# A change to a kernel

A Trainium2 kernel in raw Bass. Each change is traced through the code before it is run; then its result is given, and at the end why.

## The inputs

From the reference program:

~~~python
kernel_name = 'mk_adaln_d1_jaxref_r4_19ba95'
~~~

The reference program's inputs, by name, type and shape:

~~~text
L0_attn_u: float32 [2, 2048, 512]
L0_attn_W_in: float32 [2320, 512]
L0_attn_W_conv: float32 [1280, 1, 4]
L0_attn_b_conv: float32 [1280]
L0_attn_dt_bias: float32 [16]
L0_attn_A_log: float32 [16]
L0_attn_Dp: float32 [16]
L0_attn_norm_w: float32 [1024]
L0_attn_W_out: float32 [512, 1024]
L0_ffn_wq_gate: int32 [1408, 512]
L0_ffn_s_gate: float32 [1408]
L0_ffn_wq_up: int32 [1408, 512]
L0_ffn_s_up: float32 [1408]
L0_ffn_wq_down: int32 [512, 1408]
L0_ffn_s_down: float32 [512]
L0_c: float32 [2, 512]
L0_wmod: float32 [512, 3072]
~~~

## The kernel

This version passes the check below. Parts that the changes do not touch are left out, as marked.

~~~python
from contextlib import ExitStack
import concourse.bass as bass
from concourse import mybir
F32 = mybir.dt.float32
FR = mybir.dt.float32r
I32 = mybir.dt.int32
ALU = mybir.AluOpType
ACT = mybir.ActivationFunctionType
AX_X = mybir.AxisListType.X
P = 128
# ... lines 11 to 17 stand in the diff
    return n - 1
def after(n):
    return n + 1
def wait(eng, sem, n, per, c):
    v = count(n, per, c)
    if v > 0:
        eng.wait_ge(sem, v)
# ... lines 25 to 28 left out
def spread_gate(nc, dve, out, cols, done):
    nc.vector.tensor_copy(out, cols.unsqueeze(2).broadcast_to([P, out.shape[1], P])).then_inc(done, 1)
class Setup:
    ROWS = 3
    def __init__(self, nc, T, A, sem):
        self.nc, self.T, self.A = nc, T, A
        KD = T.D // P
        Z, X0 = T.DI - T.ZQ, T.DI + T.H
        self.c_in, self.param_in, self.row_in, self.wout_in = (
            sem(s) for s in ("c_in", "param_in", "row_in", "wout_in"))
        self.mod_in = [[sem(f"mod_in{s}_{half}") for half in range(2)] for s in range(6)]
        self.silu_c_done, self.mod_done, self.mod_read, self.cols_done, self.cols_read = (
            sem(s) for s in ("silu_c_done", "mod_done", "mod_read", "cols_done", "cols_read"))
# ... lines 42 to 44 left out
        self.win_high, self.win_low, self.const_step = sem("win_high"), sem("win_low"), sem("const_step")
# ... lines 46 to 65 left out
        T, A = self.T, self.A
# ... lines 67 to 76 left out
    def sync(self, sp, load_x):
        nc, T, A = self.nc, self.T, self.A
        KH = T.DI // P // 2
# ... lines 80 to 107 left out
    def gpsimd(self, pool, rstd):
        nc, T, A = self.nc, self.T, self.A
        step = self.const_step
        nc.gpsimd.memset(A.ident[:], 0.0).then_inc(step, 1)
        nc.gpsimd.memset(A.triu[:], 1.0).then_inc(step, 1)
        nc.gpsimd.memset(T.neg_half[:], -0.5).then_inc(step, 1)
        nc.gpsimd.memset(A.ones[:], 1.0).then_inc(step, 1)
        pool.wait_ge(step, 4)
        nc.gpsimd.affine_select(out=A.ident[:], in_=A.ident[:], compare_op=ALU.not_equal, fill=1.0,
# ... lines 117 to 123 stand in the diff
        pool.wait_ge(self.win_low, 2)
        nc.gpsimd.memset(A.raw[:, :, 0:3], 0.0).then_inc(step, 1)
        for b in range(2):
            pool.wait_ge(self.win_low, 4 + b)
            nc.gpsimd.memset(A.S[b][:], 0.0).then_inc(step, 1)
# ... lines 129 to 134 left out
        A = self.A
# ... lines 136 to 145 left out
        nc, A = self.nc, self.A
# ... lines 147 to 162 left out
        A = self.A
# ... lines 164 to 167 left out
    def wout_scale(self, act):
        A, KH = self.A, len(self.wo_stage)
# ... lines 170 to 174 left out
        A = self.A
# ... lines 176 to 181 left out
        nc, T, A = self.nc, self.T, self.A
# ... lines 183 to 198 left out
        nc, A = self.nc, self.A
# ... lines 200 to 223 left out
        T, A = self.T, self.A
# ... lines 225 to 235 left out
    def section(self, pe, s):
        KD = self.T.D // P
# ... lines 238 to 246 left out
        A = self.A
# ... lines 248 to 257 left out
        T, A = self.T, self.A
# ... lines 259 to 266 left out
        A = self.A
# ... lines 268 to 274 left out
def mixer_stage(nc, T, A, ff, ctx):
    D, DI, H, HD = T.D, T.DI, T.H, T.HD
    KD, KI = D // P, DI // P
    KH = KI // 2
    MX = T.CD // P
    SC, NC = T.SC, T.SC // P
    N = 2 * T.S // SC
    HH = H // 2
    W = HH * HD
    SP_STEPS = 17
    T_USES, A_USES = 12, 18
    X0 = DI + H
    ZQ = T.ZQ
    Z = DI - ZQ
# ... lines 289 to 295 stand in the diff
    a_filled, a_emptied = sem("a_filled"), sem("a_emptied")
    t_filled, t_emptied = sem("t_filled"), sem("t_emptied")
# ... lines 298 to 305 stand in the diff
    rstd_step, XD_done, y_summed, gate_z, gated, rs_step, out_step = (
        sem(s) for s in ("rstd_step", "XD_done", "y_summed", "gate_z", "gated", "rs_step", "out_step"))
# ... lines 308 to 324 left out
    def a_wait(eng, sem_, n, key, back):
        r, off = a_slot(n, key)
        wait(eng, sem_, n, A_USES, off + r + back)
        return accs[r % 2] if n != N else state
# ... lines 329 to 347 left out
    NWQ = T.wq.shape[0] // P
    EXTRA = (6, 11)
    assert NWQ == 2 * N + 1
    def wq_chunk(n, s):
        return 2 * n + s + sum(n >= e for e in EXTRA)
# ... lines 353 to 359 left out
    def _(sp):
# ... lines 361 to 370 left out
                    .then_inc(x_in[c], 16)
        def prologue():
# ... lines 373 to 379 stand in the diff
            q = wq_chunk(n, s)
            wait(sp, widened, q, 1, 1)
            sp.dma_start(wq_rows(T.wf, q), A.wst[:]).then_inc(wq_out, 16)
# ... lines 383 to 439 left out
    def _(pool):
# ... lines 441 to 477 left out
        def turn(n, b):
            u = before(n)
            own, bef, nxt = has_own(n), has_before(n), has_next(n)
# ... lines 481 to 493 left out
    def _(act):
        def evac_ln(n, b, turn_n):
            for j in range(2):
# ... lines 497 to 499 left out
                for q in range(2):
                    k = 2 * j + q
                    last = nc.scalar.activation(h32[:, k, :], ps[:, q * SC:(q + 1) * SC], ACT.Identity,
                                                bias=T.modc[:, 2 * (n == N), k, b:b + 1],
                                                scale=T.modc[:, 2 * (n == N) + 1, k, b:b + 1])
                last.then_inc(t_emptied, 1)
        def widen(n, s):
# ... lines 507 to 512 stand in the diff
        def widen_second(n):
            if n != N - 1:
                widen(n, 1)
        def evac_tile(n, b, m):
            ps = a_wait(act, a_filled, n, ("m", m), 1)
            wait(act, tail_step, n, 2, 0)
            wait(act, yoff_done, before(n), 2 * NC, 0)
            nc.scalar.activation(A.raw[:, m, 3:3 + SC], ps[:, 0:SC], ACT.Copy)
# ... lines 521 to 527 stand in the diff
            ps = a_wait(act, a_filled, n, ("z", j), 1)
# ... lines 529 to 531 left out
            nc.scalar.activation(A.siluz[:, c, f * W:e], ps[:, 0:e - f * W], ACT.Silu).then_inc(a_emptied, 1)
        def evac_zdt(n, b, c):
            ps = a_wait(act, a_filled, n, ("zdt", c), 1)
            if c == 0:
                wait(act, gated, before(n), NC, 0)
                wait(act, softplus_step, before(n), SP_STEPS, 0)
            nc.scalar.activation(A.zdt[b][:, c, :], ps[:, 0:ZQ + H], ACT.Copy).then_inc(a_emptied, 1)
        def silu_q(n, b):
            a_wait(act, a_emptied, n, ("zdt", 1), 1)
# ... lines 541 to 589 left out
        def first():
# ... lines 591 to 619 left out
            silu_z(n, 0)
# ... lines 621 to 626 stand in the diff
            silu_tile(n, b, 6)
# ... lines 628 to 637 left out
            exp_decay(n, 0, 0)
# ... lines 639 to 644 stand in the diff
            if bef:
                evac_x(n, u, 0)
            if own:
# ... lines 648 to 652 left out
            if bef:
# ... lines 654 to 659 stand in the diff
            if bef:
                evac_x(n, u, 1)
            if own:
                evac_tile(n, b, 4)
            if bef:
# ... lines 665 to 671 stand in the diff
                evac_tile(n, b, 6)
# ... lines 673 to 675 left out
            if own:
# ... lines 677 to 680 left out
            if bef:
# ... lines 682 to 687 stand in the diff
                square(u, 1)
                evac_g(n, u, 1)
            if own:
# ... lines 691 to 698 left out
            if own:
# ... lines 700 to 705 left out
            if own:
# ... lines 707 to 712 stand in the diff
            evac_x(n, u, 0)
# ... lines 714 to 735 left out
    def _(dve):
        def stats(n, c):
            wait(dve, x_in[c], n, 16, 16)
            wait(dve, rstd_step, n, 2 * NC, 2 * c + 2 - 2 * NC)
            wait(dve, normed, before(n), NC, c + 1)
            wait(dve, stats_step, n, 2 * NC, 2 * c + 2 - 2 * NC)
            nc.vector.bn_stats(A.bst[c][:], A.xl[c][:]).then_inc(stats_step, 1)
            wait(dve, stats_step, n, 2 * NC, 2 * c + 1)
            nc.vector.bn_aggr(A.mv[c][:], A.bst[c][:]).then_inc(stats_step, 1)
        def norm(n, turn_n, c):
            wait(dve, rstd_step, n, 2 * NC, 2 * c + 2)
            nc.vector.tensor_scalar(A.xl[c][:], A.xl[c][:], A.mv[c][:, 0:1], A.rstd[:, c:c + 1],
                                    ALU.subtract, ALU.mult).then_inc(normed, 1)
        def split_h(n, turn_n, c):
            t_wait(dve, t_emptied, turn_n, ("ln", 1), 1)
            if turn_n != -1:
                a_wait(dve, a_filled, turn_n, ("z", 3), 1)
            wait(dve, split, n, 2 * NC, 2 * c)
            s = slice(c * P, (c + 1) * P)
            h = h32[:, :, s]
            nc.vector.tensor_copy(A.hThi[:, :, s], h).then_inc(split, 1)
# ... lines 757 to 773 stand in the diff
        sp0, sp1, sp2, sp3, sp4, sp5 = A.sp
        def dt_first(n, b):
            a_wait(dve, a_emptied, n, ("zdt", 1), 1)
            wait(dve, softplus_step, n, SP_STEPS, 0)
            nc.vector.tensor_tensor(sp0[:], A.zdt[b][:, :, ZQ:ZQ + H],
                                    A.dtb[:].unsqueeze(1).broadcast_to([P, NC, H]), ALU.add) \
                .then_inc(softplus_step, 1)
# ... lines 781 to 805 stand in the diff
            wait(dve, cs_out, n, 16, 0)
            wait(dve, diff_done, n, 2 * NC, 0)
            nc.vector.tensor_copy(A.s3[:, 0:2 * NC * H], small[:, 0:2 * NC * H]).then_inc(sums_step, 1)
            wait(dve, sums_step, n, 3, 1)
            nc.vector.tensor_tensor(A.s3[:, 2 * NC * H:3 * NC * H], A.s3[:, NC * H:2 * NC * H],
                                    A.s3[:, 0:NC * H], ALU.subtract).then_inc(sums_step, 1)
            nc.vector.tensor_copy(A.csT[:], small[0:NC * H, 2 * P:3 * P]).then_inc(sums_step, 1)
        def diff(u, c, f):
            if f == 0:
                wait(dve, cs_in[c], u, 16, 16)
                wait(dve, sums_step, u, 3, 3)
# ... lines 817 to 820 left out
        def mask_G(u):
            wait(dve, G_done, u, 1, 1)
            wait(dve, M_done, u, 2 * NC, 0)
            nc.vector.tensor_tensor(A.Gm[:], small[:, 0:NC * P].rearrange("p (c l) -> p c l", c=NC),
                                    A.triu[:].unsqueeze(1).broadcast_to([P, NC, P]), ALU.mult).then_inc(G_masked, 1)
# ... lines 826 to 837 left out
        def decay_X(n, u, c):
# ... lines 839 to 843 left out
            nc.vector.tensor_tensor(A.X[:].rearrange("p (h d) -> p h d", h=H),
                                    A.X[:].rearrange("p (h d) -> p h d", h=H),
                                    A.e3[:, o:o + H].unsqueeze(2).broadcast_to([P, H, HD]),
                                    ALU.mult).then_inc(Xdec_done, 1)
        def read_yoff(n, u, b, c, f):
            wait(dve, yoff_done, u, 2 * NC, 2 * c + f + 1)
            if f == 0:
                if c:
                    t_wait(dve, t_filled, n, ("g", 0, 1), 1)
                elif u != 0:
                    t_wait(dve, t_filled, u, ("g", 1, 1), 1)
# ... lines 855 to 861 stand in the diff
                nc.vector.tensor_tensor(heads(A.S[1 - b], f), heads(A.S[1 - b], f), e3(1, c, f),
                                        ALU.mult).then_inc(S_step, 1)
        def read_ydiag(u, c, f):
            wait(dve, ydiag_done, u, 2 * NC, 2 * c + f + 1)
            wait(dve, XD_done, u, NC, c + 1)
            nc.vector.tensor_tensor(A.XD[:, f * W:(f + 1) * W], ydiag[:, 0:W], A.XD[:, f * W:(f + 1) * W],
                                    ALU.add).then_inc(ydiag_read, 1)
        def gate(n, u, b, c):
            wait(dve, yoff_read, u, 2 * NC, 2 * c + 2)
            wait(dve, ydiag_read, u, 2 * NC, 2 * c + 2)
            nc.vector.tensor_tensor(A.yt[:], A.yt[:], A.XD[:], ALU.add).then_inc(y_summed, 1)
            wait(dve, y_summed, u, NC, c + 1)
            a_wait(dve, a_emptied, u, ("z", 2 * c + 1), 1)
            nc.vector.tensor_tensor(A.yt[:, 0:Z], A.yt[:, 0:Z], A.siluz[:, c, :], ALU.mult).then_inc(gate_z, 1)
            wait(dve, siluq_done, u, 1, 1)
            nc.vector.tensor_tensor(A.yt[:, Z:], A.yt[:, Z:], A.zdt[1 - b][:, c, 0:ZQ], ALU.mult).then_inc(gated, 1)
            wait(dve, gate_z, u, NC, c + 1)
        def read_state(u, b, c, f):
# ... lines 880 to 882 left out
            nc.vector.tensor_tensor(s, state[:, 0:W], s, ALU.add).then_inc(S_step, 1)
        def low_g(n, u, c):
            wait(dve, ghi_done, u, NC, c + 1)
            ps = t_wait(dve, t_filled, n, ("g", c, 0), 1)
# ... lines 887 to 907 stand in the diff
            setup.vector(dve, lambda: [stats(0, c) for c in range(NC)], lambda: [norm(0, -1, c) for c in range(NC)],
                         lambda: [split_h(0, -1, c) for c in range(NC)])
        def first():
            n, b = 0, 0
            setup.low(dve, 2)
# ... lines 913 to 941 stand in the diff
            norm(after(n), n, 1)
# ... lines 943 to 946 left out
            split_h(after(n), n, 0)
# ... lines 948 to 954 stand in the diff
            if bef:
                mask_G(u)
                scores(u, 0, 0)
                scores(u, 0, 1)
# ... lines 959 to 984 stand in the diff
                read_yoff(n, u, b, 1, 0)
# ... lines 986 to 1021 stand in the diff
                tails(n, b)
            if nxt:
                split_h(after(n), n, 1)
            if own:
# ... lines 1026 to 1071 left out
    def _(pe):
# ... lines 1073 to 1099 left out
        def project_tile(n, m):
            ps = a_wait(pe, a_emptied, n, ("m", m), -1)
            o = X0 + m * P
            mm = product(ps[:, 0:SC],
                         [(lambda w, a, k=k: Win[w][:, k, o:o + P], lambda w, a, k=k: hT[a][:, k, :])
                          for k in range(KD)], PARTS)
            mm.then_inc(a_filled, 1)
        def project_z(n, j):
            ps = a_wait(pe, a_emptied, n, ("z", j), -1)
            c, f = divmod(j, 2)
            s = slice(c * P, (c + 1) * P)
            o, e = f * W, min((f + 1) * W, Z)
            mm = product(ps[:, 0:e - o],
                         [(lambda w, a, k=k: hT[a][:, k, s], lambda w, a, k=k: Win[w][:, k, o:e])
                          for k in range(KD)], PARTS)
            mm.then_inc(a_filled, 1)
        def scores_G(n, u, b):
            wait(pe, silu_done, u, MX, MX)
            wait(pe, sums_step, n, 3, 0)
# ... lines 1119 to 1123 left out
        def cumulate(n):
            wait(pe, softplus_step, n, SP_STEPS, SP_STEPS)
            wait(pe, G_masked, n, 1, 0)
            a = A.a[:, :, :].rearrange("p c h -> p (c h)")
            nc.tensor.matmul(small[:, 0:NC * H], A.triu[:], a, start=True, stop=True)
            nc.tensor.matmul(small[:, NC * H:2 * NC * H], A.ones[:], a, start=True, stop=True)
            mm = nc.tensor.matmul(small[0:NC * H, 2 * P:3 * P], a, A.triu[:], start=True, stop=True)
# ... lines 1131 to 1137 stand in the diff
            s = slice(c * P, (c + 1) * P)
            for f in range(2):
                wait(pe, silu_done, u, MX, 4 * f + 4)
                ps = t_wait(pe, t_emptied, n, ("x", c, f), -(n != N))
                for q in range(4):
                    mm = nc.tensor.transpose(ps[:, q * P:(q + 1) * P], A.xc[1 - b][:, 4 * f + q, s], A.ident[:])
                mm.then_inc(t_filled, 1)
        def transpose_B(n, u, b, c):
            s = slice(c * P, (c + 1) * P)
            wait(pe, silu_done, u, MX, MX - 1)
            ps = t_wait(pe, t_emptied, n, ("x", c, 2), -(n != N))
            nc.tensor.transpose(ps[:, 0:P], A.xc[1 - b][:, MX - 2, s], A.ident[:]).then_inc(t_filled, 1)
        def y_off(u, b, c, f):
            s = slice(c * P, (c + 1) * P)
            wait(pe, silu_done, u, MX, MX)
            wait(pe, yoff_read, u, 2 * NC, 2 * c + f)
# ... lines 1154 to 1160 stand in the diff
                wait(pe, S_step, before(u), 4 * NC, 0)
            nc.tensor.matmul(yoff[:, 0:W], A.xc[1 - b][:, MX - 1, s], A.S[1 - b][:, f * W:(f + 1) * W],
                             start=True, stop=True).then_inc(yoff_done, 1)
        def y_diag(n, u, c, f):
            wait(pe, M_done, u, 2 * NC, 2 * c + f + 1)
            t_wait(pe, t_emptied, n, ("x", c, f), 1)
            wait(pe, ydiag_read, u, 2 * NC, 2 * c + f)
            for h in range(HH):
                g = f * HH + h
                mm = nc.tensor.matmul(ydiag[:, h * HD:(h + 1) * HD], A.L[c][:, g, :],
                                      A.X[:, g * HD:(g + 1) * HD], start=True, stop=True)
            mm.then_inc(ydiag_done, 1)
        def states(n, u, c, f):
            wait(pe, Xdec_done, u, NC, c + 1)
            t_wait(pe, t_emptied, n, ("x", c, 2), 1)
            if f:
                wait(pe, S_step, u, 4 * NC, 4 * c + 3)
            else:
                wait(pe, S_step, u, 4 * NC, 4 * c)
            nc.tensor.matmul(state[:, 0:W], A.Btok[:], A.X[:, f * W:(f + 1) * W],
                             start=True, stop=True).then_inc(state_done, 1)
        def transpose_g(n, u, c):
            wait(pe, gated, u, NC, c + 1)
            for f in range(2):
                if n != N:
                    ps = t_wait(pe, t_emptied, n, ("g", c, f), -1)
                elif f == 0:
                    ps = t_wait(pe, t_emptied, n, ("g", c, 0), 0)
                else:
                    wait(pe, glo_done, u, NC, c + 1)
                for q in range(4):
                    k = 4 * f + q
                    mm = nc.tensor.transpose(ps[:, q * P:(q + 1) * P], A.yt[:, k * P:(k + 1) * P], A.ident[:])
                mm.then_inc(t_filled, 1)
# ... lines 1195 to 1246 left out
        def turn(n, b):
            u = before(n)
            own, bef, nxt = has_own(n), has_before(n), has_next(n)
            if bef:
                scores_G(n, u, b)
            if own:
                project_zdt(n, 0)
            if bef:
                y_off(u, b, 0, 0)
            if own:
# ... lines 1257 to 1267 stand in the diff
            if bef:
                y_diag(n, u, 0, 1)
            if own:
                project_tile(n, 2)
                project_tile(n, 3)
            if bef:
                states(n, u, 0, 0)
            if own:
# ... lines 1276 to 1290 left out
            if bef:
                y_diag(n, u, 1, 0)
            if own:
                cumulate(n)
                project_tile(n, 8)
            if bef:
                project_out(n, u, 0)
            if own:
# ... lines 1299 to 1317 stand in the diff
            if bef:
                states(n, u, 1, 1)
            if own:
                project_z(n, 3)
            if bef:
                project_out(n, u, 1)
        def drain(project):
# ... lines 1325 to 1327 left out
            wait(pe, split, N, 2 * NC, 2 * NC)
            project(0, 0)
            wait(pe, a_emptied, N, A_USES, -2)
# ... lines 1331 to 1360 left out
class FeedForward:
# ... lines 1362 to 1366 left out
        self.nc, self.T, self.B = nc, T, B
        self.KD, self.KH = T.D // P, T.HID // P
        self.N = len(self.TURNS)
        self.NC = [size // P for _, _, size in self.TURNS]
# ... lines 1371 to 1377 left out
        self.stats_step, self.rstd_step, self.normed, self.split, self.down_read, self.summed = (
            sem(s) for s in ("ff_stats_step", "ff_rstd_step", "ff_normed", "ff_split", "down_read", "summed"))
        self.flag_step, self.flag_turned = sem("flag_step"), sem("flag_turned")
# ... lines 1381 to 1390 left out
    def hidden_tile(self, t, part, m):
        B, KH = self.B, self.KH
# ... lines 1393 to 1399 left out
        T, B = self.T, self.B
# ... lines 1401 to 1415 left out
        B, T = self.B, self.T
# ... lines 1417 to 1430 left out
        nc, B = self.nc, self.B
# ... lines 1432 to 1442 left out
        nc, B = self.nc, self.B
# ... lines 1444 to 1451 left out
        B, q, size = self.B, self.KH * t + m, self.TURNS[t][2]
# ... lines 1453 to 1456 left out
    def evac_ln(self, act, t, tiles):
        T, B, KD = self.T, self.B, self.KD
# ... lines 1459 to 1466 left out
    def scalar(self, act):
        KD = self.KD
# ... lines 1469 to 1477 left out
        nc, B = self.nc, self.B
# ... lines 1479 to 1488 left out
        B = self.B
# ... lines 1490 to 1492 left out
    def split_h(self, dve, t):
        nc, B, KD, size = self.nc, self.B, self.KD, self.TURNS[t][2]
        for k in range(KD):
            wait(dve, self.t_emptied, t - 1, KD, k + 1)
            if k == 0:
                wait(dve, self.up_done, t, self.KH, 0)
                wait(dve, self.split, t - 1, 2 * KD, 0)
            h32, hi, lo = B.h32[:, k, 0:size], self.h(t, 0, k), self.h(t, 1, k)
            nc.vector.tensor_copy(hi, h32).then_inc(self.split, 1)
            wait(dve, self.split, t - 1, 2 * KD, 2 * k + 1)
            nc.vector.tensor_tensor(lo, h32, hi.bitcast(F32), ALU.subtract).then_inc(self.split, 1)
    def hidden(self, dve, t, m):
        nc, B, q, size = self.nc, self.B, self.KH * t + m, self.TURNS[t][2]
# ... lines 1506 to 1513 left out
        nc.vector.scalar_tensor_tensor(hid, self.ups[m % 2][:, 0:size], self.T.sup[:, m:m + 1], B.sg[m % 2][:, 0:size],
                                       ALU.mult, ALU.mult).then_inc(self.hid_step, 1)
# ... lines 1516 to 1519 left out
    def vector_flag(self, dve):
        nc, B = self.nc, self.B
# ... lines 1522 to 1528 stand in the diff
                        self.T.gate2c[:, :, b], self.rows_spread)
    def read_rows(self, dve):
# ... lines 1531 to 1534 left out
        B = self.B
# ... lines 1536 to 1560 left out
        nc, B = self.nc, self.B
# ... lines 1562 to 1568 left out
        nc, B = self.nc, self.B
# ... lines 1570 to 1584 left out
        nc, B, KD, KH = self.nc, self.B, self.KD, self.KH
# ... lines 1586 to 1631 left out
def adaln_block(nc, T):
    T.D, T.DI, T.CD, T.H, T.HD, T.S, T.HID = 512, 1024, 1280, 16, 64, 2048, 1408
    T.NIN = T.DI + T.CD + T.H
    T.SC, T.SC2 = 256, 512
    T.ZQ = 256
    KD, KI, MX, KH = T.D // P, T.DI // P, T.CD // P, T.HID // P
    NC = T.SC // P
    T.x1 = nc.dram_tensor("x1_scratch", [2, T.S, T.D], F32, kind="Internal").ap()
    T.wf = nc.dram_tensor("widened_scratch", list(T.wq.shape), F32, kind="Internal").ap()
    T.cs_d = nc.dram_tensor("sums_scratch", [NC, T.H, P], F32, kind="Internal").ap()
    with ExitStack() as outer:
        def sb(ctx, name, shape, dt=F32):
            return ctx.enter_context(nc.sbuf_tensor(name, shape, dt))
        psum = [outer.enter_context(nc.psum_tensor(f"bank{i}", [P, 512], F32)) for i in range(8)]
        T.modc = sb(outer, "modc", [P, 4, KD, 2])
        T.neg_half = sb(outer, "neg_half", [P, 1])
        T.gate2c, T.wtop = sb(outer, "gate2_cols", [P, KD, 2]), sb(outer, "wtop", [P, 1])
        T.params = sb(outer, "params", [P, MX + KI + 2 * KH + KD])
        T.sgate, T.sup = T.params[:, MX + KI:MX + KI + KH], T.params[:, MX + KI + KH:MX + KI + 2 * KH]
# ... lines 1651 to 1654 left out
        T.gate_row = [sb(outer, f"gate_row{b}", [P, T.D]) for b in range(2)]
        with ExitStack() as ctx:
# ... lines 1657 to 1661 left out
            zdt0 = sb(ctx, "z_dt0", [P, NC, T.ZQ + T.H])
            A.xl = [sb(ctx, f"x_tile{c}", [P, T.D]) for c in range(NC)]
            A.wst = sb(ctx, "wq_rows", [P, 512])
# ... lines 1665 to 1668 left out
            A.wconv, A.bconv = sb(ctx, "wconv", [P, MX, 4]), T.params[:, 0:MX]
# ... lines 1670 to 1676 stand in the diff
            A.bst = [sb(ctx, f"bn_stats{c}", [P, 6]) for c in range(NC)]
            A.mv = [sb(ctx, f"mean_var{c}", [P, 2]) for c in range(NC)]
            A.rstd, A.rs, A.ssq = (sb(ctx, s, [P, NC]) for s in ("rstd", "inv_rms", "square_sum"))
            A.tail = [sb(ctx, f"conv_tail{b}", [P, MX, 3]) for b in range(2)]
            A.xc = [xc0, sb(ctx, "xBC1", [P, MX, T.SC])]
            A.siluz = sb(ctx, "silu_z", [P, NC, T.DI - T.ZQ])
            A.zdt = [zdt0, sb(ctx, "z_dt1", [P, NC, T.ZQ + T.H])]
            A.sp = [sb(ctx, f"softplus{j}", [P, NC, T.H]) for j in range(6)]
# ... lines 1685 to 1721 left out
def kernel(**inputs):
# ... lines 1723 to 1730 left out
        return nc.dram_tensor(name, a.shape, mybir.dt.from_np(a.dtype), kind="ExternalInput").ap()
    T = Tensors()
    T.x = put("x", inputs["L0_attn_u"])
# ... lines 1734 to 1736 left out
    T.winT = put("W_inT", np.concatenate([w_in[:, :di], w_in[:, -h:], w_in[:, di:-h]], axis=1))
    T.woutT = put("W_outT", np.asarray(inputs["L0_attn_W_out"]).T)
    T.wconv = put("W_conv", inputs["L0_attn_W_conv"])
    T.bconv = put("b_conv", inputs["L0_attn_b_conv"])
    T.dtb = put("dt_bias_in", inputs["L0_attn_dt_bias"])
    T.alog = put("A_log", inputs["L0_attn_A_log"])
    T.Dp = put("Dp", inputs["L0_attn_Dp"])
    T.normw = put("norm_w", inputs["L0_attn_norm_w"])
    wq = [np.ascontiguousarray(np.asarray(inputs[f"L0_ffn_wq_{w}"]).T).reshape(-1, 512) for w in ("gate", "up", "down")]
    T.wq = put("wqT", np.concatenate(wq, axis=0))
    T.sgate_in = put("s_gate", inputs["L0_ffn_s_gate"])
    T.sup_in = put("s_up", inputs["L0_ffn_s_up"])
    T.sdown = put("s_down", inputs["L0_ffn_s_down"])
    T.cT = put("cT_in", np.asarray(inputs["L0_c"]).T)
    T.wmod = put("w_mod", inputs["L0_wmod"])
    T.out = nc.dram_tensor("out", inputs["L0_attn_u"].shape, F32, kind="ExternalOutput").ap()
# ... lines 1753 to 1755 left out
~~~

## The check

Each version is built for the chip and then run in the instruction-level simulator with its race detector on. The run must end, and the outputs must be finite and agree with the reference within bounds. A version can fail by a data race, a semaphore race, a deadlock, NaN or inf, wrong values, a read of memory that it has not written, or a refusal by the build. The simulator fills memory that was never written with NaN and refuses most reads of bytes that still belong to an earlier tile. The race detector takes semaphore waits and drains, with what follows from them, as order. Queue order serves between TensorE's matmuls and transposes, except in the row-tile case below; on another engine it does not order a compute instruction's write after an earlier compute instruction's read, whatever the distance. It also counts as data races, when nothing orders them, two engines on one PSUM bank and 32-partition quadrant, reads included; two matmuls from different row tiles of one tiling mode into one bank and quadrant; and two Pool instructions in which different Q7 cores both read or both write the same 16 partitions, the cores being counted from each operand's start partition. A wait on an engine's compute instruction covers its earlier compute instructions. Most reads of SBUF or PSUM bytes last written under another tensor's name are refused, padding included.

## Change 1, to the kernel above

~~~diff
--- before.py
+++ after.py
@@ -11,7 +11,7 @@
 EPS = 1e-5
 FLOOR = 0.25
 ZERO_POINT = 128.0
-EXACT_INT = 4096.0
+EXACT_SQUARE = 4096.0 ** 2
 def count(n, per, c):
     return n * per + c
 def before(n):
@@ -117,7 +117,6 @@
                                 base=0, pattern=[[-1, P]], channel_multiplier=1).then_inc(step, 1)
         nc.gpsimd.affine_select(out=A.triu[:], in_=A.triu[:], compare_op=ALU.is_ge, fill=0.0,
                                 base=0, pattern=[[1, P]], channel_multiplier=-1).then_inc(step, 1)
-        nc.gpsimd.memset(T.wtop[:], 0.0).then_inc(step, 1)
         for b in range(2):
             nc.gpsimd.memset(A.tail[b][:], 0.0).then_inc(step, 1)
         rstd()
@@ -289,7 +288,8 @@
     sem = lambda name: ctx.enter_context(nc.semaphore(name))
     setup = Setup(nc, T, A, sem)
     resid_in, cs_out = sem("resid_in"), sem("cs_out")
-    wq_in, wq_out, widened, measured = (sem(s) for s in ("wq_in", "wq_out", "widened", "measured"))
+    wq_in, wq_out, widened, measured, top_step = (
+        sem(s) for s in ("wq_in", "wq_out", "widened", "measured", "top_step"))
     ghi_done, glo_done = sem("ghi_done"), sem("glo_done")
     x_in, cs_in, x1_out = ([sem(f"{s}{c}") for c in range(NC)] for s in ("x_in", "cs_in", "x1_out"))
     cs_done, G_done = sem("cs_done"), sem("G_done")
@@ -298,8 +298,9 @@
     yoff_done, ydiag_done, state_done = sem("yoff_done"), sem("ydiag_done"), sem("state_done")
     silu_done, siluq_done, e3_done, edt_done, decay_done, sq_done = (
         sem(s) for s in ("silu_done", "siluq_done", "e3_done", "edt_done", "decay_done", "sq_done"))
-    stats_step, normed, split, conv_step, softplus_step, sums_step = (
-        sem(s) for s in ("stats_step", "normed", "split", "conv_step", "softplus_step", "sums_step"))
+    stats_step, normed, split, softplus_step, sums_step = (
+        sem(s) for s in ("stats_step", "normed", "split", "softplus_step", "sums_step"))
+    conv_even, conv_odd = sem("conv_even"), sem("conv_odd")
     tail_step, diff_done, G_masked, M_done, Xdec_done = (
         sem(s) for s in ("tail_step", "diff_done", "G_masked", "M_done", "Xdec_done"))
     yoff_read, ydiag_read, S_step = sem("yoff_read"), sem("ydiag_read"), sem("S_step")
@@ -373,7 +374,7 @@
             setup.sync(sp, lambda: load_x(0, 0))
         def load_wq(n, s):
             q = wq_chunk(n, s)
-            wait(sp, measured, q, 2, 0)
+            wait(sp, measured, q, 1, 0)
             wait(sp, wq_out, q, 16, 0)
             sp.dma_start(A.wst[:].bitcast(I32), wq_rows(T.wq, q)).then_inc(wq_in, 16)
         def store_wq(n, s):
@@ -507,6 +508,16 @@
             wait(act, wq_in, wq_chunk(n, s), 16, 16)
             nc.scalar.activation(A.wst[:], A.wst[:].bitcast(I32), ACT.Copy, bias=-ZERO_POINT) \
                 .then_inc(widened, 1)
+        def measure(n, s):
+            q = wq_chunk(n, s)
+            wait(act, wq_out, q, 16, 16)
+            nc.scalar.activation(A.wst[:], A.wst[:], ACT.Square, accum_out=A.wsq[:, q:q + 1]).then_inc(measured, 1)
+        def measure_extra(n):
+            if n in EXTRA:
+                measure(n, -1)
+        def measure_second(n):
+            if n != N - 1:
+                measure(n, 1)
         def widen_extra(n):
             if n in EXTRA:
                 widen(n, -1)
@@ -521,7 +532,7 @@
             nc.scalar.activation(A.xc[b][:, m, :], ps[:, 0:SC], ACT.Identity, bias=A.bconv[:, m:m + 1],
                                  scale=A.wconv[:, m, 3:4]).then_inc(a_emptied, 1)
         def silu_tile(n, b, m):
-            wait(act, conv_step, n, 3 * MX, 3 * (m + 1))
+            wait(act, (conv_even, conv_odd)[m % 2], n, 3 * MX // 2, 3 * (m // 2 + 1))
             x = A.xc[b][:, m, :]
             nc.scalar.activation(x, x, ACT.Silu).then_inc(silu_done, 1)
         def silu_z(n, j):
@@ -621,6 +632,7 @@
             silu_q(n, b)
             silu_tile(n, b, 4)
             setup.wout_hi(act)
+            measure(n, 0)
             silu_tile(n, b, 5)
             silu_z(n, 1)
             setup.wout_scale(act)
@@ -639,6 +651,7 @@
             exp_decay(n, 0, 1)
             exp_decay(n, 1, 0)
             exp_decay(n, 1, 1)
+            measure_second(n)
         def turn(n, b):
             u = before(n)
             own, bef, nxt = has_own(n), has_before(n), has_next(n)
@@ -654,6 +667,7 @@
                 evac_B(n, u, 0)
             if own:
                 evac_tile(n, b, 2)
+                widen_extra(n)
                 silu_q(n, b)
                 evac_tile(n, b, 3)
                 silu_tile(n, b, 0)
@@ -665,7 +679,7 @@
                 evac_B(n, u, 1)
             if own:
                 evac_tile(n, b, 5)
-                widen_extra(n)
+                measure_extra(n)
                 silu_tile(n, b, 1)
                 silu_tile(n, b, 2)
                 silu_tile(n, b, 3)
@@ -682,6 +696,7 @@
                 scale_out(n, u, 0)
             if own:
                 evac_tile(n, b, 9)
+                measure(n, 0)
                 silu_z(n, 0)
                 silu_tile(n, b, 5)
             if bef:
@@ -707,6 +722,7 @@
                 exp_decay(n, 1, 0)
                 exp_sums(n)
                 exp_decay(n, 1, 1)
+                measure_second(n)
         def drain():
             n, u = N, N - 1
             ff.silu_gate(act, 0, 0)
@@ -757,17 +773,19 @@
             wait(dve, split, n, 2 * NC, 2 * c + 1)
             nc.vector.tensor_tensor(A.hTlo[:, :, s], h, A.hThi[:, :, s].bitcast(F32),
                                     ALU.subtract).then_inc(split, 1)
-        def conv(n, b, m):
-            a_wait(dve, a_emptied, n, ("m", m), 1)
-            for j in range(3):
-                if j:
-                    wait(dve, conv_step, n, 3 * MX, 3 * m + j)
-                nc.vector.scalar_tensor_tensor(A.xc[b][:, m, :], A.raw[:, m, j:j + SC], A.wconv[:, m, j:j + 1],
-                                               A.xc[b][:, m, :], ALU.mult, ALU.add).then_inc(conv_step, 1)
+        def conv(n, b, m, j):
+            done, q = (conv_even, conv_odd)[m % 2], 3 * (m // 2) + j
+            if j == 0:
+                a_wait(dve, a_emptied, n, ("m", m), 1)
+            else:
+                wait(dve, done, n, 3 * MX // 2, q)
+            nc.vector.scalar_tensor_tensor(A.xc[b][:, m, :], A.raw[:, m, j:j + SC], A.wconv[:, m, j:j + 1],
+                                           A.xc[b][:, m, :], ALU.mult, ALU.add).then_inc(done, 1)
         def tails(n, b):
             if n == N - 1:
                 return
-            wait(dve, conv_step, n, 3 * MX, 3 * MX)
+            wait(dve, conv_even, n, 3 * MX // 2, 3 * MX // 2)
+            wait(dve, conv_odd, n, 3 * MX // 2, 3 * MX // 2)
             wait(dve, tail_step, n, 2, 0)
             nc.vector.tensor_copy(A.tail[b][:], A.raw[:, :, SC:SC + 3]).then_inc(tail_step, 1)
             nc.vector.tensor_copy(A.raw[:, :, 0:3], A.tail[1 - b][:]).then_inc(tail_step, 1)
@@ -781,25 +799,32 @@
             wait(dve, softplus_step, n, SP_STEPS, 1)
             nc.vector.scalar_tensor_tensor(sp1[:], sp0[:], -1.0, sp0[:], ALU.mult, ALU.min) \
                 .then_inc(softplus_step, 1)
-        def softplus(n):
-            wait(dve, edt_done, n, 1, 1)
-            step = [2]
-            def did(ins):
-                ins.then_inc(softplus_step, 1)
-                step[0] += 1
-                wait(dve, softplus_step, n, SP_STEPS, step[0])
-            did(nc.vector.tensor_scalar(sp2[:], sp1[:], 2.0, None, ALU.add))
-            did(nc.vector.reciprocal(sp2[:], sp2[:]))
-            did(nc.vector.tensor_tensor(sp3[:], sp1[:], sp2[:], ALU.mult))
-            did(nc.vector.tensor_tensor(sp4[:], sp3[:], sp3[:], ALU.mult))
-            did(nc.vector.tensor_scalar(sp5[:], sp4[:], 1.0 / 15.0, None, ALU.mult))
-            for k in (13, 11, 9, 7, 5, 3):
-                did(nc.vector.scalar_tensor_tensor(sp5[:], sp5[:], 1.0 / k, sp4[:], ALU.add, ALU.mult))
-            did(nc.vector.scalar_tensor_tensor(sp5[:], sp5[:], 1.0, sp3[:], ALU.add, ALU.mult))
-            did(nc.vector.tensor_scalar(sp0[:], sp0[:], 0.0, None, ALU.max))
-            did(nc.vector.scalar_tensor_tensor(sp5[:], sp5[:], 2.0, sp0[:], ALU.mult, ALU.add))
-            nc.vector.tensor_tensor(A.a[:], sp5[:], A.negA[:].unsqueeze(1).broadcast_to([P, NC, H]),
-                                    ALU.mult).then_inc(softplus_step, 1)
+        def softplus(n, s):
+            if s == 0:
+                wait(dve, edt_done, n, 1, 1)
+                ins = nc.vector.tensor_scalar(sp2[:], sp1[:], 2.0, None, ALU.add)
+            else:
+                wait(dve, softplus_step, n, SP_STEPS, s + 2)
+            if s == 1:
+                ins = nc.vector.reciprocal(sp2[:], sp2[:])
+            elif s == 2:
+                ins = nc.vector.tensor_tensor(sp3[:], sp1[:], sp2[:], ALU.mult)
+            elif s == 3:
+                ins = nc.vector.tensor_tensor(sp4[:], sp3[:], sp3[:], ALU.mult)
+            elif s == 4:
+                ins = nc.vector.tensor_scalar(sp5[:], sp4[:], 1.0 / 15.0, None, ALU.mult)
+            elif 5 <= s <= 10:
+                ins = nc.vector.scalar_tensor_tensor(sp5[:], sp5[:], 1.0 / (23 - 2 * s), sp4[:], ALU.add, ALU.mult)
+            elif s == 11:
+                ins = nc.vector.scalar_tensor_tensor(sp5[:], sp5[:], 1.0, sp3[:], ALU.add, ALU.mult)
+            elif s == 12:
+                ins = nc.vector.tensor_scalar(sp0[:], sp0[:], 0.0, None, ALU.max)
+            elif s == 13:
+                ins = nc.vector.scalar_tensor_tensor(sp5[:], sp5[:], 2.0, sp0[:], ALU.mult, ALU.add)
+            elif s == 14:
+                ins = nc.vector.tensor_tensor(A.a[:], sp5[:], A.negA[:].unsqueeze(1).broadcast_to([P, NC, H]),
+                                              ALU.mult)
+            ins.then_inc(softplus_step, 1)
         def sums(n):
             wait(dve, cs_done, n, 1, 1)
             wait(dve, e3_done, n, 1, 0)
@@ -855,7 +880,7 @@
                 wait(dve, sq_done, u, NC, c)
                 wait(dve, e3_done, u, 1, 1)
                 if u == 0 and c == 0:
-                    dve.wait_ge(setup.const_step, 12)
+                    dve.wait_ge(setup.const_step, 11)
             nc.vector.tensor_tensor(heads(A.yt, f), yoff[:, 0:W].rearrange("p (h d) -> p h d", h=HH), e3(0, c, f),
                                     ALU.mult).then_inc(yoff_read, 1)
             if u != N - 1 or c == 0:
@@ -887,21 +912,12 @@
             nc.vector.tensor_tensor(A.gTlo[:, :, :].rearrange("p k t -> p (k t)"), ps[:, 0:W],
                                     A.gThi[:, :, :].rearrange("p k t -> p (k t)").bitcast(F32),
                                     ALU.subtract).then_inc(glo_done, 1)
-        def measure(n, s):
-            q = wq_chunk(n, s)
-            wait(dve, widened, q, 1, 1)
-            wait(dve, measured, q, 2, 0)
-            nc.vector.tensor_reduce(A.wm1[:], A.wst[:], AX_X, ALU.max, apply_absolute_value=True) \
-                .then_inc(measured, 1)
-            wait(dve, measured, q, 2, 1)
-            nc.vector.tensor_tensor(T.wtop[:], T.wtop[:], A.wm1[:], ALU.max).then_inc(measured, 1)
-        def measure_extra(n):
-            if n in EXTRA:
-                measure(n, -1)
-        def measure_second(n):
-            if n != N - 1:
-                measure(n, 1)
-            else:
+        def top_square(n):
+            if n == N - 1:
+                wait(dve, measured, NWQ, 1, 0)
+                nc.vector.tensor_reduce(T.wtop[:], A.wsq[:], AX_X, ALU.max).then_inc(top_step, 1)
+        def exact_flag(n):
+            if n == N - 1:
                 ff.vector_flag(dve)
                 ff.vector_spread(dve)
         def prologue():
@@ -913,29 +929,62 @@
             dve.wait_ge(setup.row_in, 16 * setup.ROWS)
             dt_first(n, b)
             setup.low(dve, 3)
-            dve.wait_ge(setup.const_step, 10)
-            conv(n, b, 0)
+            dve.wait_ge(setup.const_step, 9)
+            conv(n, b, 0, 0)
+            conv(n, b, 0, 1)
+            conv(n, b, 0, 2)
             setup.minus_A(dve)
-            conv(n, b, 1)
+            conv(n, b, 1, 0)
+            conv(n, b, 1, 1)
+            conv(n, b, 1, 2)
             setup.gate(dve, 2)
             setup.low(dve, 4)
             setup.low(dve, 5)
-            softplus(n)
-            conv(n, b, 2)
-            conv(n, b, 3)
+            softplus(n, 0)
+            softplus(n, 1)
+            softplus(n, 2)
+            softplus(n, 3)
+            softplus(n, 4)
+            softplus(n, 5)
+            softplus(n, 6)
+            softplus(n, 7)
+            softplus(n, 8)
+            softplus(n, 9)
+            softplus(n, 10)
+            softplus(n, 11)
+            softplus(n, 12)
+            softplus(n, 13)
+            softplus(n, 14)
+            conv(n, b, 2, 0)
+            conv(n, b, 2, 1)
+            conv(n, b, 2, 2)
+            conv(n, b, 3, 0)
+            conv(n, b, 3, 1)
+            conv(n, b, 3, 2)
             setup.vectors(dve, 3)
-            conv(n, b, 4)
-            conv(n, b, 5)
+            conv(n, b, 4, 0)
+            conv(n, b, 4, 1)
+            conv(n, b, 4, 2)
+            conv(n, b, 5, 0)
+            conv(n, b, 5, 1)
+            conv(n, b, 5, 2)
             sums(n)
-            conv(n, b, 6)
-            conv(n, b, 7)
+            conv(n, b, 6, 0)
+            conv(n, b, 6, 1)
+            conv(n, b, 6, 2)
+            conv(n, b, 7, 0)
+            conv(n, b, 7, 1)
+            conv(n, b, 7, 2)
             stats(after(n), 0)
             stats(after(n), 1)
             setup.vectors(dve, 4)
-            measure(n, 0)
             norm(after(n), n, 0)
-            conv(n, b, 8)
-            conv(n, b, 9)
+            conv(n, b, 8, 0)
+            conv(n, b, 8, 1)
+            conv(n, b, 8, 2)
+            conv(n, b, 9, 0)
+            conv(n, b, 9, 1)
+            conv(n, b, 9, 2)
             setup.gate(dve, 5)
             setup.scale_gate(dve)
             setup.spread(dve)
@@ -948,7 +997,6 @@
             tails(n, b)
             setup.wout_lo(dve)
             split_h(after(n), n, 1)
-            measure_second(n)
         def turn(n, b):
             u = before(n)
             own, bef, nxt = has_own(n), has_before(n), has_next(n)
@@ -959,26 +1007,57 @@
                 read_yoff(n, u, b, 0, 0)
                 scores(u, 1, 0)
                 read_yoff(n, u, b, 0, 1)
+            if own:
+                conv(n, b, 0, 0)
+            if bef:
                 read_ydiag(u, 0, 0)
             if own:
-                conv(n, b, 0)
+                conv(n, b, 0, 1)
                 dt_first(n, b)
-                conv(n, b, 1)
+                conv(n, b, 0, 2)
+                conv(n, b, 1, 0)
             if bef:
                 read_ydiag(u, 0, 1)
+            if own:
+                conv(n, b, 1, 1)
+            if bef:
                 decay_X(n, u, 0)
+            if own:
+                conv(n, b, 1, 2)
+            if bef:
                 gate(n, u, b, 0)
                 read_state(u, b, 0, 0)
             if own:
-                conv(n, b, 2)
+                conv(n, b, 2, 0)
             if bef:
                 read_state(u, b, 0, 1)
             if own:
-                conv(n, b, 3)
-                softplus(n)
+                softplus(n, 0)
+                conv(n, b, 2, 1)
+                softplus(n, 1)
+                conv(n, b, 3, 0)
+                softplus(n, 2)
+                conv(n, b, 2, 2)
+                softplus(n, 3)
+                conv(n, b, 3, 1)
+                softplus(n, 4)
+                softplus(n, 5)
+                conv(n, b, 3, 2)
+                softplus(n, 6)
+                softplus(n, 7)
             if bef:
                 scores(u, 1, 1)
+            if own:
+                softplus(n, 8)
+                softplus(n, 9)
+            if bef:
                 low_g(n, u, 0)
+            if own:
+                softplus(n, 10)
+                softplus(n, 11)
+                softplus(n, 12)
+                softplus(n, 13)
+                softplus(n, 14)
             if nxt:
                 stats(after(n), 0)
             if bef:
@@ -986,36 +1065,51 @@
             if nxt:
                 stats(after(n), 1)
             if own:
-                measure_extra(n)
+                conv(n, b, 4, 0)
                 sums(n)
-                conv(n, b, 4)
-                conv(n, b, 5)
-                conv(n, b, 6)
-                conv(n, b, 7)
+                conv(n, b, 4, 1)
+                conv(n, b, 5, 0)
+                conv(n, b, 4, 2)
+                conv(n, b, 5, 1)
+                conv(n, b, 6, 0)
+                conv(n, b, 5, 2)
+                conv(n, b, 6, 1)
+                conv(n, b, 7, 0)
+                conv(n, b, 6, 2)
+                conv(n, b, 7, 1)
             if bef:
                 read_ydiag(u, 1, 0)
-            measure(n, 0)
+            if own:
+                conv(n, b, 7, 2)
             if bef:
                 read_yoff(n, u, b, 1, 1)
                 read_ydiag(u, 1, 1)
                 decay_X(n, u, 1)
                 gate(n, u, b, 1)
+            if own:
+                conv(n, b, 8, 0)
             if nxt:
                 norm(after(n), n, 0)
             if own:
-                conv(n, b, 8)
-            if bef:
-                low_g(n, u, 1)
+                conv(n, b, 8, 1)
             if nxt:
                 norm(after(n), n, 1)
+            if own:
+                top_square(n)
+                conv(n, b, 8, 2)
+            if bef:
+                low_g(n, u, 1)
+            if own:
+                conv(n, b, 9, 0)
             if bef:
                 read_state(u, b, 1, 0)
             if own:
+                conv(n, b, 9, 1)
                 diff(n, 0, 0)
-                conv(n, b, 9)
+                conv(n, b, 9, 2)
                 diff(n, 0, 1)
                 diff(n, 1, 0)
-                measure_second(n)
+                exact_flag(n)
             if nxt:
                 split_h(after(n), n, 0)
             if own:
@@ -1131,7 +1225,7 @@
             mm.then_inc(cs_done, 1)
         def turn_flag(n):
             if n == N - 1:
-                wait(pe, measured, NWQ, 2, 0)
+                pe.wait_ge(top_step, 1)
                 wait(pe, sums_step, n, 3, 3)
                 ff.turn_flag(pe)
         def transpose_x(n, u, b, c):
@@ -1154,7 +1248,7 @@
             if u == 0 and c == 0 and f == 0:
                 pe.wait_ge(setup.gate_step, 8)
                 pe.wait_ge(setup.rows_read, 2)
-                pe.wait_ge(setup.const_step, 12)
+                pe.wait_ge(setup.const_step, 11)
             if c:
                 wait(pe, S_step, u, 4 * NC, 4 * c)
             else:
@@ -1257,11 +1351,11 @@
                 project_zdt(n, 1)
             if bef:
                 transpose_x(n, u, b, 0)
+                transpose_B(n, u, b, 0)
+            if own:
+                project_tile(n, 0)
+            if bef:
                 y_off(u, b, 0, 1)
-                transpose_B(n, u, b, 0)
-            if own:
-                project_tile(n, 0)
-            if bef:
                 y_diag(n, u, 0, 0)
             if own:
                 project_tile(n, 1)
@@ -1299,19 +1393,18 @@
                 project_tile(n, 9)
             if bef:
                 y_off(u, b, 1, 1)
+            if bef:
+                y_diag(n, u, 1, 1)
+            if own:
+                project_z(n, 0)
+            if bef:
+                states(n, u, 1, 0)
+            if own:
+                project_z(n, 1)
+            if bef:
+                transpose_g(n, u, 1)
             if own:
                 turn_flag(n)
-            if bef:
-                y_diag(n, u, 1, 1)
-            if own:
-                project_z(n, 0)
-            if bef:
-                states(n, u, 1, 0)
-            if own:
-                project_z(n, 1)
-            if bef:
-                transpose_g(n, u, 1)
-            if own:
                 project_z(n, 2)
             if nxt:
                 transpose_ln(after(n), n)
@@ -1522,7 +1615,7 @@
         dve.wait_ge(self.flag_turned, 1)
         nc.vector.tensor_reduce(B.top1[:], self.flag_bank[0:1, 3 * P:4 * P], AX_X, ALU.max).then_inc(self.flag_step, 1)
         dve.wait_ge(self.flag_step, 1)
-        nc.vector.tensor_scalar(B.flag[:], B.top1[:], EXACT_INT, None, ALU.is_gt).then_inc(self.flag_step, 1)
+        nc.vector.tensor_scalar(B.flag[:], B.top1[:], EXACT_SQUARE, None, ALU.is_gt).then_inc(self.flag_step, 1)
     def vector_spread(self, dve):
         for b in range(2):
             spread_gate(self.nc, dve, self.B.hid[b][:].rearrange("p (k j) -> p k j", k=self.KD),
@@ -1670,7 +1763,7 @@
             A.normw, A.sdown = T.params[:, MX:MX + KI], T.params[:, MX + KI + 2 * KH:MX + KI + 2 * KH + KD]
             A.gate1c = sb(ctx, "gate1_cols", [P, KD, 2])
             A.gtmp = [sb(ctx, f"gate_sign{i}", [P, KD, 2]) for i in range(2)]
-            A.wm1 = sb(ctx, "wmax", [P, 1])
+            A.wsq = sb(ctx, "wq_squares", [P, T.wq.shape[0] // P])
             A.dtb, A.negA, A.Drow = sb(ctx, "dt_bias", [P, T.H]), sb(ctx, "negA", [P, T.H]), sb(ctx, "Drow", [P, T.H])
             A.xr = sb(ctx, "x_resid", [P, T.D])
             A.ob = sb(ctx, "branch", [P, T.D])
~~~

### Trace

1. Hunks in the diff's order.
 - `EXACT_INT` becomes `EXACT_SQUARE = 4096.0 ** 2`.
 - The Pool memset of `T.wtop` goes, so `const_step` has one increment fewer.
 - `top_step` is new; `conv_step` splits into `conv_even` and `conv_odd`.
 - `load_wq` waits on `measured` at one per chunk.
 - `measure` moves from Vector to Scalar: a Square in place on `A.wst` with `accum_out=A.wsq[:, q:q + 1]`.
 - `widen_extra` moves earlier on Scalar; `measure` calls are placed.
 - `conv` takes one tap per call; `softplus` takes one step per call.
 - `const_step` waits go 12 to 11 and 10 to 9.
 - `top_square` and `exact_flag` are new on Vector, whose turn order is interleaved.
 - On PE, `turn_flag` waits on `top_step` and moves behind `transpose_g(n, u, 1)`; `y_off(u, b, 0, 1)` moves behind `transpose_B` and `project_tile(n, 0)`.
 - `A.wm1` [P, 1] becomes `A.wsq` [P, 33].

2. `const_step`. Old increments: four memsets, two selects, `wtop`, two tails, raw (10), two for `A.S` (12). New: 4 + 2 + 2 + 1 = 9, then 11. The wait of 9 covers raw and both tails; 11 covers both states. Every printed wait of 10 or 12 was lowered to match. Waits in left-out lines cannot be inspected. `T.wtop` loses its initial zero; the reduce now writes all of [P, 1] before PE reads it, so no unwritten read arises there.

3. Chunk numbering for `wsq`. N = 2·2048/256 = 16 and NWQ = 33. `wq_chunk`: (0,0) is 0, (5,1) is 11, (6,-1) is 12, (6,0) is 13, (11,-1) is 22+(-1)+2 = 23, (10,1) is 22, (15,0) is 32. Chunk (15,1) is skipped. All 33 columns get exactly one write, so the reduce over `A.wsq` meets no NaN.

4. Ownership of `A.wst`. For chunk q: the load waits `measured >= q` and `wq_out >= 16q`; widen waits `wq_in >= 16q+16`; the store waits `widened >= q+1`; measure waits `wq_out >= 16q+16`. Could Square overwrite bytes that the store still reads? The full 16 increments of that store are awaited, and the Trainium skill's DMA page says only the full 16 means all data landed. Could the next load overwrite the Square's operand? `wait(sp, measured, q, 1, 0)` holds it. Only one store is in flight at a time, so no other DMA can fill its count. Widen and measure on Scalar are linked through the store's wait on `widened`. The four accesses form a closed chain.

5. Meaning of the flag. Quantised weights less 128 lie within ±128, so a row of 512 sums to at most 512·16384 = 8388608, below 16777216. Larger data with sum ≤ 4096² still has every magnitude ≤ 4096. The test stays on the safe side and gives 0 for ordinary byte-range weights. The ScalarE page lists Square and an accumulator output, and both operands are fp32 SBUF. Growth is 128 bytes a partition; no total can be formed.

6. Conv counts. MX = 10, so each parity has five tiles and 15 increments, which is `3 * MX // 2`. Even order in `turn`: (0,0..2), (2,0..2), (4,0..2), (6,0..2), (8,0..2); odd tiles run 1, 3, 5, 7, 9 likewise. Even between `conv(2,1)`, `conv(3,0)`, `conv(2,2)` each parity stays sequential. `conv(n, b, 2, 1)` waits 15n+4: three for tile 0 plus its own tap 0. `conv(9, 2)` waits 15n+14. `silu_tile(8)` waits 15n+15. `tails` awaits both totals, and next-turn `evac_tile` waits `tail_step`, which protects `A.raw`. No tap reads a sum that has not landed.

7. Softplus counts. `dt_first` gives 2, steps 0 to 14 give 15, total 17 = SP_STEPS. Step s waits 17n+s+2, the value after s earlier steps. Step 5 uses 1/13, step 10 uses 1/3, as before. Step 0 waits `edt_done`. Overwriting `sp2` is safe since `dt_first` waits 17n. `cumulate` still waits for all 17.

8. Does the earlier `softplus(n, 0)` deadlock? It now precedes `conv(2,1)`, and Scalar runs `silu_tile` 1, 2, 3 after `evac_tile(5)`. If the activation that raises `edt_done` stood behind `silu_tile(2)`, Vector and Scalar would lock. Its line is left out. Five Scalar lines sit between `evac_x(n, u, 0)` and `evac_B(n, u, 0)`, room for two `evac_zdt`, two tiles and one more; that fits but proves nothing. The printed lines show no cycle.

9. Vector turn with PE. `conv(0,0)` before `read_ydiag(0,0)` needs tile 0, and PE issues `project_tile(n, 0)` ahead of `y_diag(0,0)`. `read_yoff(0,1)` needs `y_off(0,1)`, now after tile 0; that tile needs only a slot freed by Scalar's evacuations, and `y_off(0,1)` needs `yoff_read` +1 from `read_yoff(0,0)`, already issued. `conv(1,0)` needs tile 1, issued before `y_diag(0,1)`. `conv(2,0)` needs tile 2, issued before `states(0,0)`. `transpose_B` keeps its place in the ring (x0, x1, B). `conv(8,0)` follows `gate(u,1)`, whose feeds follow tile 9; tile 8 is earlier still. `conv(9,0)` follows `low_g(u,1)`, and Scalar evacuates tile 9 before `evac_g(u,1)`. No printed pair waits both ways.

10. Last turn, n = 15. `top_square` waits `measured >= 33`, met by `measure(15,0)` after `evac_tile(9)`. Vector reaches `top_square` only after `gate(u,1)`, needing `y_diag(1,1)` from PE. Would `turn_flag` block that? It now stands after `y_diag(1,1)`, `states(1,0)` and `transpose_g(1)`; the latter needs `gated`, which precedes `top_square`. PE then waits `top_step >= 1`, and nothing before `top_square` needs later PE work in printed lines. `exact_flag` follows `diff(1,0)`. `sums_step` 3,3 still precedes the flag's bank write, and it covers `mask_G` and `sums` on Vector.

11. SP queue. `load_wq(n, 1)` now depends on Scalar's `measure(n, 0)`, and `measure_second` makes Scalar wait for a store. Could SP sit behind something needing later Scalar work? SP's turn order is left out, as are the `widen(n, 0)` calls. In the old turn, `square(u,1)` needed `gate(u,1)`, which followed Vector's `measure(n,0)` and hence `widened`. So `widen(n,0)` precedes `square(u,1)`; no printed line between `evac_tile(9)` and `square(u,1)` holds it, which puts it before `measure(n,0)`. For turn 0 its place is unseen.

12. Weighing. Counts, buffers and legality hold up. The riskiest new access is the in-place Square on `A.wst`, closed by `wait(act, wq_out, q, 16, 16)` and by `load_wq`'s wait on `measured`. What remains is a deadlock through unseen SP or Scalar ordering, which no printed line shows. The forecast is a pass.

Verdict before the run: it passes the check (chance of passing: 80 in 100).

### Result

The version passed the check.

## Why change 1 passed

A near version deadlocked:

~~~text
DeadlockException: Deadlock detected!
simulate(): machine quiescent with 11 timeline(s) still parked — deadlock:
  Core 0: ACT waits for PE, PE waits for DVE, DVE waits for ACT.
  The program has branches, so an instruction said to be still to come may never run.
  Core 0: ACT is stuck at I-4229 (EventSemaphore, just before kernel.py:543): a_filled (Sem191) is 281 and must be >= 282. PE I-16459 (Matmult, kernel.py:1183) would add 1, but comes 22 instructions after I-16434, where PE is stuck; 8 more instructions would add to it.
[cut]
~~~

From that version to this one:

~~~diff
--- before.py
+++ after.py
@@ -697,7 +697,7 @@
             if own:
                 evac_tile(n, b, 9)
+                measure(n, 0)
                 silu_z(n, 0)
                 silu_tile(n, b, 5)
-                measure(n, 0)
             if bef:
                 square(u, 1)
@@ -1082,5 +1082,4 @@
             if own:
                 conv(n, b, 7, 2)
-            top_square(n)
             if bef:
                 read_yoff(n, u, b, 1, 1)
@@ -1097,4 +1096,5 @@
                 norm(after(n), n, 1)
             if own:
+                top_square(n)
                 conv(n, b, 8, 2)
             if bef:
@@ -1394,17 +1394,16 @@
             if bef:
                 y_off(u, b, 1, 1)
+            if bef:
+                y_diag(n, u, 1, 1)
+            if own:
+                project_z(n, 0)
+            if bef:
+                states(n, u, 1, 0)
+            if own:
+                project_z(n, 1)
+            if bef:
+                transpose_g(n, u, 1)
             if own:
                 turn_flag(n)
-            if bef:
-                y_diag(n, u, 1, 1)
-            if own:
-                project_z(n, 0)
-            if bef:
-                states(n, u, 1, 0)
-            if own:
-                project_z(n, 1)
-            if bef:
-                transpose_g(n, u, 1)
-            if own:
                 project_z(n, 2)
             if nxt:
~~~

The weak place is the last turn, where three engines hand the weight flag round. `turn_flag` on PE waits `pe.wait_ge(top_step, 1)`. `top_square` on Vector waits `wait(dve, measured, NWQ, 1, 0)`, which is 33. The thirty-third increment comes from `measure(n, 0)` on Scalar, for chunk 32.

In the near version Scalar ran `silu_z(n, 0)` before that `measure`, and PE ran `turn_flag` before `project_z(n, 0)`. The message gives that ring: ACT waits for PE, PE for DVE, DVE for ACT. Scalar's stall on `a_filled` >= 282 is 15·18 + 12, so it falls in turn 15, likely in `silu_z(n, 0)`. The increment it lacks lies behind PE's stuck instruction, likely `turn_flag`.

Here `measure(n, 0)` stands ahead of `silu_z(n, 0)`, so it waits on no z product. `turn_flag` stands after `project_z(n, 1)` and `transpose_g(n, u, 1)`. Its place behind `y_diag(n, u, 1, 1)` matters because `top_square` now follows `gate(n, u, b, 1)`, which needs `y_diag(n, u, 1, 1)`; the old PE place would close another ring (not run).

The deciding rule comes from the code and the message: each engine issues in order, so an awaited increment must not stand behind the waiter.

On a chip. No chip run of this version is shown, and a pass in the simulator leaves that open.

The trace in hindsight. The forecast was right. Step 10 decided it on the PE and Vector side: `turn_flag` stands after `y_diag(1,1)`, and `gated` precedes `top_square`. It stopped short of the ring that the near version hit. It notes `measure(15,0)` "after `evac_tile(9)`" but never sets it against `silu_z(n, 0)`, which waits on PE. Step 12 accordingly names the Square on `A.wst` as the riskiest access, where the near version shows the order of flag work. Steps 8 and 11 rested on left-out lines: the place of the `edt_done` producer, SP's order and the `widen(n, 0)` calls. The result settles both doubts as to deadlock in the simulator.

To carry over. When a reduction that gates a PE wait moves to another in-order engine, trace the last turn's chain through every engine and check that no producer stands behind a wait on work that the gated engine issues later.
